# A change to a kernel

A Trainium2 kernel in raw Bass. Each change is traced through the code before it is run; then its result is given, and at the end why.

## The inputs

From the reference program:

~~~python
kernel_name = 'mk_gnn_resnorm_d2_gnn_r8_15daa0'
~~~

The reference program's inputs, by name, type and shape:

~~~text
x: float32 [12500, 256]
src: int32 [200000]
dst: int32 [200000]
edge_weight: float32 [200000]
L0_gnn_U: float32 [4, 256, 16]
L0_gnn_Dmat: float32 [256, 256]
L0_gnn_head_w: float32 [4]
L1_gnn_W_l: float32 [256, 256]
L1_gnn_b_l: float32 [256]
L1_gnn_W_r: float32 [256, 256]
~~~

## The kernel

This version passes the check below. Parts that the changes do not touch are left out, as marked.

~~~python
from contextlib import ExitStack
import concourse.bass as bass
from concourse import mybir
P = 128
ALU = mybir.AluOpType
ACT = mybir.ActivationFunctionType
AX_X = mybir.AxisListType.X
F32 = mybir.dt.float32
I32 = mybir.dt.int32
U32 = mybir.dt.uint32
ETA, LAM = 0.5, 0.1
STEP = ETA * LAM
MIX = 0.5
LOWEST = -1.0e38
OUT_OF_RANGE = float(1 << 20)
def wait(engine, semaphore, count):
    if not isinstance(count, int) or count > 0:
        engine.wait_ge(semaphore, count)
def rounds(engine, n, body):
    body(0)
    with engine.Fori(1, n) as i:
        body(i)
def gnn_kernel(nc, x, src, dst, U, Dmat, head_w, W_l, b_l, W_r, out):
    N, D = x.shape
    E, = src.shape
    H, _, R = U.shape
    F = H * R
    KD = D // P
    NB = -(-N // P)
    GB = 7
    NG = NB // GB
    GN = GB * P
    NP = NB * P
    TAIL = N - (NB - 1) * P
    C = 34
    NCH = 46
    COLS = C * NCH
    EP = COLS * P
    ELAST = E - COLS * (P - 1)
    ROW = F + 2 * H
    FW = 64
    NF = E // FW
    NK = -(-NF // FW)
    FTAIL = NF - (NK - 1) * FW
    S1 = 3
    LOOK = S1 * C
    assert NG * GB == NB and NG % 2 == 0 and NCH % 2 == 0 and NG < NCH // S1 and 0 < ELAST <= COLS and NF * FW == E
    assert E <= EP and D == 2 * P
    zu_rows = nc.dram_tensor("zu_rows", (NP, F), F32, kind="Internal").ap()
    z_at_start = nc.dram_tensor("z_at_start", (EP, F), F32, kind="Internal").ap()
    rows0 = nc.dram_tensor("rows0", (EP, ROW), F32, kind="Internal").ap()
    x1 = nc.dram_tensor("x1", (NP, D), F32, kind="Internal").ap()
    rows1 = nc.dram_tensor("rows1", (EP, D), F32, kind="Internal").ap()
    own = [nc.dram_tensor(f"own{k}", (NP, D), F32, kind="Internal").ap() for k in range(2)]
    residual = [nc.dram_tensor(f"residual{k}", (NP, D), F32, kind="Internal").ap() for k in range(2)]
    with ExitStack() as ctx:
        def sb(name, shape, dt=F32):
            return ctx.enter_context(nc.sbuf_tensor("sb_" + name, shape, dt))
        def bank(name):
            return ctx.enter_context(nc.psum_tensor("ps_" + name, [P, 512], F32))
        def sem(name):
            return ctx.enter_context(nc.semaphore(name))
        def sems(name, n):
            return [sem(f"{name}{i}") for i in range(n)]
        big = sb("big", [P, S1 * C * D])
        slot1 = [big[:, s * C * D:(s + 1) * C * D].rearrange("p (c f) -> p c f", f=D) for s in range(S1)]
        at = [0]
        def in_big(words):
            at[0] += words
            assert at[0] <= S1 * C * D
            return big[:, at[0] - words:at[0]]
# ... lines 72 to 80 left out
        row0 = [rows0_words[:, s * C * ROW:(s + 1) * C * ROW].rearrange("p (c f) -> p c f", f=ROW) for s in range(2)]
        col_i = rows0_words[:, 0:COLS].bitcast(I32)
        same, ends = (rows0_words[:, k * COLS:(k + 1) * COLS] for k in (1, 2))
        Wraw = in_big(2 * KD * D).rearrange("p (w k n) -> p w k n", w=2, k=KD)
        Dm = in_big(KD * D).rearrange("p (k n) -> p k n", k=KD)
        DtD = in_big(KD * D).rearrange("p (k n) -> p k n", k=KD)
        yg = [big[:, s * GB * D:(s + 1) * GB * D].rearrange("p (b f) -> p b f", f=D) for s in range(2)]
        aggn = [big[:, 2 * GB * D + s * GB * F:2 * GB * D + (s + 1) * GB * F].rearrange("p (b f) -> p b f", f=F)
                for s in range(2)]
        xg = [sb(f"xg{s}", [P, GB, D])[:, :, :] for s in range(2)]
        hg = [sb(f"hg{s}", [P, GB, D])[:, :, :] for s in range(2)]
        ng1 = [sb(f"ng{s}", [P, GB, D])[:, :, :] for s in range(2)]
        ng0 = [n.rearrange("p b f -> p (b f)")[:, 0:GB * ROW].rearrange("p (b f) -> p b f", f=ROW) for n in ng1]
        tileT = [sb(f"tileT{s}", [P, 4 * P]) for s in range(2)]
        src_i = sb("src_i", [P, COLS + LOOK], I32)
        keep = sb("keep", [P, COLS])
        scratch = sb("scratch", [P, 1536])
        ident = sb("ident", [P, P])
        shift = sb("shift", [P, P])
        wrap = sb("wrap", [P, P])
# ... lines 101 to 105 left out
        part_i = sb("part_i", [P, 1], I32)
        part = sb("part", [P, 1])
        Uc = sb("Uc", [P, KD, F])
        M = sb("M", [P, KD, D])
        G = sb("G", [F, D])
        WT = sb("WT", [P, 2, KD, D])
# ... lines 112 to 125 left out
        inv = sb("inv", [P, NB])
# ... lines 127 to 140 left out
        rec = sb("rec", [P, GB, H])
        stats = [sb(f"stats{s}", [P, GB, 6]) for s in range(2)]
        mv = [sb(f"mv{s}", [P, GB, 2]) for s in range(2)]
        rstd = [sb(f"rstd{s}", [P, GB]) for s in range(2)]
        shiftm = [sb(f"shiftm{s}", [P, GB]) for s in range(2)]
        zhead = sb("zhead", [P, F])
        got = scratch[:, 0:D]
        T = [bank("T0"), bank("T1")]
        O = [bank("O0"), bank("O1")]
        B = [bank("B0"), bank("B1")]
        Q = [bank("Q0"), bank("Q1")]
        pads_set = sem("pads_set"); zero_set = sem("zero_set"); fences_loaded = sem("fences_loaded"); edges_loaded = sem("edges_loaded")
        weights_loaded = sem("weights_loaded"); iotas_done = sem("iotas_done"); consts_done = sem("consts_done")
        zero_filled = sems("zero_filled", 2)
        ZERO_FIRST = NCH // 2 - NG
        xg_loaded = sems("xg_loaded", 2); xg_used = sems("xg_used", 2)
        xt_made = sem("xt_made"); xt_copied = sem("xt_copied"); zu_made = sem("zu_made"); zu_copied = sem("zu_copied")
        zu_stored = sem("zu_stored"); dve_step = sem("dve_step")
        hot_made = sems("hot_made", 2); hot_used = sems("hot_used", 2); picked_used = sems("picked_used", 2)
        hot_begun = sem("hot_begun"); compared = sem("compared"); counted = sem("counted")
        rows_known = sem("rows_known"); found_rows = sem("found_rows"); first_known = sem("first_known")
# ... lines 162 to 176 left out
        def slot_sems(name):
            return [sems(f"{name}{layer}_", 2) for layer in range(2)]
        n_gathered = slot_sems("n_gathered"); n_loaded = slot_sems("n_loaded"); n_stored = slot_sems("n_stored")
        agg_step = sem("agg_step"); n_idx = sems("n_idx", 2); n_scaled = sem("n_scaled"); n_turned = sems("n_turned", 2)
        n_copied = sems("n_copied", 2); n_made = sems("n_made", 2); n_taken = sems("n_taken", 2)
        n_summed = sems("n_summed", 2); n_stats = sems("n_stats", 2); n_mv = sems("n_mv", 2)
# ... lines 183 to 185 left out
        DA = 15
        NW = 9
        gate = sem("gate")
        block = ctx.enter_context(nc.Block())
        def edge_cols(dram, c):
            return dram.rearrange("(p c) f -> p c f", p=P)[:, bass.ds(c * C, C), :]
        def blocks(dram, g, first_block, n):
            return dram[bass.ds((g * GB + first_block) * P, n * P), :].rearrange("(b p) f -> p b f", p=P)
        def node_group(dram, g):
            return blocks(dram, g, 0, GB)
        @block.sync
        def _(sp):
# ... lines 198 to 228 left out
            def load_group(to, dram, g, done, rows=P):
                sp.dma_start(to[:, 0:GB - 1, :], blocks(dram, g, 0, GB - 1)).then_inc(done, 16)
                sp.dma_start(to[0:rows, GB - 1, :], dram[bass.ds((g * GB + GB - 1) * P, rows), :]
                             ).then_inc(done, 16)
            def store_group(dram, frm, g, done, rows=P):
                sp.dma_start(blocks(dram, g, 0, GB - 1), frm[:, 0:GB - 1, :]).then_inc(done, 16)
                sp.dma_start(dram[bass.ds((g * GB + GB - 1) * P, rows), :], frm[0:rows, GB - 1, :]
                             ).then_inc(done, 16)
            def load_x(i, s, rows=P):
                wait(sp, xg_used[s], i)
                load_group(xg[s], x, 2 * i + s, xg_loaded[s], rows)
            def store_zu(i, s):
                sp.wait_ge(zu_copied, 2 * i + s + 1)
                sp.dma_start(node_group(zu_rows, 2 * i + s), zu[:, bass.ds((2 * i + s) * GB, GB), :]
                             ).then_inc(zu_stored, 16)
# ... lines 244 to 255 left out
            def bg_load(layer, g, rows=P):
                wait(sp, bg_done[layer], g)
                load_group(xg[0], x if layer == 0 else x1, g, bg_loaded[layer], rows)
            def bg_store(layer, g):
                sp.wait_ge(bg_done[layer], g + 1)
                sp.dma_start(node_group(own[layer], g), hg[0]).then_inc(bg_stored[layer], 16)
                sp.dma_start(node_group(residual[layer], g), hg[1]).then_inc(bg_stored[layer], 16)
            sp.wait_ge(z_scattered, 16 * NB)
            sp.wait_ge(zcar_loaded, 16)
            def load_zd(i):
                for s in range(2):
                    wait(sp, zd_used[s], i)
                    sp.dma_start(zd[s], edge_cols(z_at_start, 2 * i + s)).then_inc(zd_loaded[s], 16)
            load_zd(0)
# ... lines 270 to 273 left out
                bg_load(0, i)
            load_zd(NG - 1)
            bg_store(0, NG - 2)
            bg_load(0, NG - 1, rows=TAIL)
            load_zd(NG)
            bg_store(0, NG - 1)
            with sp.Fori(NG + 1, NCH // 2) as i:
                load_zd(i)
            def node_in(layer, i, s):
                wait(sp, n_summed[layer], GB * (2 * i + s - 1))
                sp.dma_start(yg[s], node_group(own[layer], 2 * i + s)).then_inc(n_loaded[layer][s], 16)
                sp.dma_start(xg[s], node_group(residual[layer], 2 * i + s)).then_inc(n_loaded[layer][s], 16)
            def node_out(layer, i, s, rows=P):
                sp.wait_ge(n_normed[layer], 2 * i + s + 1)
                store_group(x1 if layer == 0 else out, hg[s], 2 * i + s, n_stored[layer][s], rows)
            def node_phase(layer):
                sp.wait_ge(bg_stored[layer], 32 * NG)
                for s in range(2):
                    node_in(layer, 0, s)
                with sp.Fori(1, NG // 2) as i:
                    for s in range(2):
                        node_in(layer, i, s)
                        node_out(layer, i - 1, s)
                node_out(layer, NG // 2 - 1, 0)
                node_out(layer, NG // 2 - 1, 1, rows=P if layer == 0 else TAIL)
            sp.wait_ge(mend_dve, DA)
            node_phase(0)
            for s in range(2):
                sp.wait_ge(n_stored[0][s], 32 * (NG // 2))
            def store_rows1(i, s):
                sp.wait_ge(car1_saved, S1 * i + s + 2)
                sp.dma_start(edge_cols(rows1, S1 * i + s), slot1[s]).then_inc(r_stored[s], 16)
# ... lines 306 to 321 left out
        def _(pool):
# ... lines 323 to 338 left out
            def gather(to, table, index, done, limit=None):
                more = {} if limit is None else dict(bounds_check=limit, oob_is_err=False)
                pool.indirect_dma_start(to, None, table, bass.IndirectOffsetOnAxis(ap=index.bitcast(U32), axis=0),
                                        **more).then_inc(done, 16)
# ... lines 343 to 356 left out
            def gather_zs(i):
                for s in range(2):
                    pool.wait_ge(idx_ready[s], i + 1)
                    wait(pool, sums_done[s], i)
                    pool.sem_inc(gate, 1)
                    for j in range(C):
                        gather(zs[s][:, j, :], zu_rows, idx[s][:, j:j + 1], zs_gathered[s])
# ... lines 364 to 368 left out
            pool.wait_ge(mend_dve, DA)
            pool.indirect_dma_start(rows0, bass.IndirectOffsetOnAxis(ap=end_i[:, 0:1].bitcast(U32), axis=0),
                                    got[:, 0:ROW], None, bounds_check=EP - 1, oob_is_err=False
                                    ).then_inc(mend_dma, 16)
            pool.wait_ge(mend_dma, 32)
            def node_gathers(layer):
                def body(i):
                    for s in range(2):
                        g = 2 * i + s
                        pool.wait_ge(n_idx[layer], g + 1)
                        wait(pool, n_scaled if layer == 0 else n_turned[1], g - 1 if layer == 0 else GB * (g - 1))
                        pool.sem_inc(gate, 1)
                        for b in range(GB):
                            to, table = (ng0, rows0) if layer == 0 else (ng1, rows1)
                            gather(to[s][:, b, :], table, nidx[s][:, b:b + 1], n_gathered[layer][s])
                rounds(pool, NG // 2, body)
            node_gathers(0)
            for s in range(2):
                pool.wait_ge(n_stored[0][s], 32 * (NG // 2))
            def gather_rows1(i, s):
                pool.wait_ge(idx1_ready[s], i + 1)
                wait(pool, r_stored[s], 16 * i)
                pool.sem_inc(gate, 1)
                for j in range(C):
                    gather(slot1[s][:, j, :], x1, idx[s][:, j:j + 1], r_gathered[s])
# ... lines 394 to 407 left out
        def _(pe):
            pe.wait_ge(consts_done, 6)
            def pick(i):
                for s in range(2):
                    pe.wait_ge(hot_made[s], i + 1)
                    wait(pe, picked_used[s], i)
                    for b in range(GB):
                        mm = pe.matmul(Q[s][:, b * (FW + 1):(b + 1) * (FW + 1)], onehot[s][:, b * P:(b + 1) * P],
                                       fence[:, :], start=True, stop=True)
                    mm.then_inc(hot_used[s], 1)
            rounds(pe, NG // 2, pick)
            pe.wait_ge(weights_loaded, 16 * NW)
            def project(i):
                for n in range(2 * GB + 1):
# ... lines 422 to 428 left out
                    if n > 0:
                        m, s = n - 1, (n - 1) // GB
                        if m == 0:
                            wait(pe, zu_copied, 2 * i)
                        pe.wait_ge(xt_copied, 2 * GB * i + m + 1)
                        for k in range(KD):
# ... lines 435 to 464 left out
            pe.matmul(Q[0][:, 0:NB], shift[:, :], first[:, 0:NB], start=True, stop=False)
            pe.matmul(Q[0][:, 0:NB], wrap[:, :], first[:, 1:NB + 1], start=False, stop=True).then_inc(next_made, 1)
            def background(layer):
                right_of = M if layer == 0 else WT[:, 1]
                def body(g):
                    pe.wait_ge(bg_loaded[layer], 32 * (g + 1))
                    for b in range(GB + 1):
                        if b < GB:
                            wait(pe, bg_copied[layer], GB * g + max(b - 1, 0))
                            for k in range(KD):
                                mm = pe.transpose(T[b % 2][:, k * P:(k + 1) * P], xg[0][:, b, k * P:(k + 1) * P],
                                                  ident[:, :])
                            mm.then_inc(bg_turned[layer], 1)
                        if b > 0:
                            m = b - 1
                            o = O[m % 2][:, 0:D]
                            wait(pe, bg_out[layer], GB * g + max(m - 1, 0))
                            if layer == 1:
                                pe.matmul(o, ones_row[:, :], bias[:, :], start=True, stop=False)
                            pe.wait_ge(bg_copied[layer], GB * g + m + 1)
                            for k in range(KD):
                                mm = pe.matmul(o, tileT[m % 2][:, k * P:(k + 1) * P], right_of[:, k, :],
                                               start=(layer == 0 and k == 0), stop=(k == KD - 1))
                            mm.then_inc(bg_made[layer], 1)
                rounds(pe, NG, body)
            background(0)
            pe.wait_ge(mend_dve, 5)
            for k in range(4):
                mm = pe.transpose(T[0][0:F, k * P:(k + 1) * P], scratch[:, 512 + k * F:512 + (k + 1) * F], ident[:, :])
            mm.then_inc(mend_pe, 1)
            pe.wait_ge(mend_dve, 10)
            for k in range(3):
                mm = pe.transpose(T[1][:, k * F:(k + 1) * F], scratch[0:F, 1024 + k * (P + 1):1024 + k * (P + 1) + P],
                                  ident[0:F, 0:F])
            mm.then_inc(mend_pe, 1)
            def dense(layer):
                parts = 1 if layer == 0 else KD
                width = F if layer == 0 else P
                def body(i):
                    for n in range(2 * GB + 1):
                        if n < 2 * GB:
                            s, b = n // GB, n % GB
                            if b == 0:
                                pe.wait_ge(n_scaled if layer == 0 else n_gathered[1][s],
                                           2 * i + s + 1 if layer == 0 else 16 * GB * (i + 1))
                                pe.sem_inc(gate, 1)
                            of = aggn[s] if layer == 0 else ng1[s]
                            for k in range(parts):
                                mm = pe.transpose(T[n % 2][0:width, k * P:(k + 1) * P],
                                                  of[:, b, k * width:(k + 1) * width], ident[:, :])
                            mm.then_inc(n_turned[layer], 1)
                        if n > 0:
                            m, s, b = n - 1, (n - 1) // GB, (n - 1) % GB
                            o = O[m % 2][:, 0:D]
                            wait(pe, n_taken[layer], 2 * GB * i + m - 1)
                            if layer == 0:
                                if b == 0:
                                    pe.wait_ge(n_loaded[layer][s], 32 * (i + 1))
                                pe.matmul(o, ident[:, :], yg[s][:, b, :], start=True, stop=False)
                            pe.wait_ge(n_copied[layer], 2 * GB * i + m + 1)
                            for k in range(parts):
                                mm = pe.matmul(o, tileT[m % 2][0:width, k * P:(k + 1) * P],
                                               G[:, :] if layer == 0 else WT[:, 0, k, :],
                                               start=(layer == 1 and k == 0), stop=(k == parts - 1))
                            mm.then_inc(n_made[layer], 1)
                rounds(pe, NG // 2, body)
            dense(0)
            background(1)
            pe.wait_ge(mend_dve, DA + 3)
            for k in range(KD):
                mm = pe.transpose(T[0][:, k * P:(k + 1) * P], scratch[:, 512 + k * P:512 + (k + 1) * P], ident[:, :])
            mm = pe.transpose(T[0][:, KD * P:(KD + 1) * P], scratch[:, 512 + KD * P:512 + (KD + 1) * P], ident[:, :])
            mm.then_inc(mend_pe, 1)
            pe.wait_ge(mend_dve, DA + 7)
            for k in range(KD):
                mm = pe.transpose(T[1][:, k * P:(k + 1) * P], scratch[:, 1024 + k * (P + 1):1024 + k * (P + 1) + P],
                                  ident[:, :])
            mm.then_inc(mend_pe, 1)
            dense(1)
        @block.scalar
        def _(act):
            z_flat = z_at_start.rearrange("(p a) f -> p (a f)", p=P)
            def fill(k, q):
                wait(act, zero_filled[q], 16 * k)
                k = 2 * k + q
                act.dma_start(z_flat[:, bass.ds(k * C * F, C * F)].rearrange("p (a c) -> p a c", a=4),
                              zero[:, :].unsqueeze(1).broadcast_to([P, 4, C * F // 4])).then_inc(zero_filled[q], 16)
            act.wait_ge(zero_set, 1)
            rounds(act, ZERO_FIRST, lambda k: [fill(k, q) for q in range(2)])
            def project(i):
                for s in range(2):
                    for b in range(GB):
                        n = s * GB + b
                        if b in (0, GB // 2):
                            fill(ZERO_FIRST + 2 * i + s, int(b > 0))
                        act.wait_ge(xt_made, 2 * GB * i + n + 1)
                        act.copy(tileT[n % 2][:, 0:KD * P], T[n % 2][:, 0:KD * P]).then_inc(xt_copied, 1)
                    act.sem_inc(xg_used[s], 1)
                    act.wait_ge(zu_made, 2 * i + s + 1)
                    act.copy(zu[:, bass.ds((2 * i + s) * GB, GB), :],
                             B[s][:, 0:GB * F].rearrange("p (b f) -> p b f", f=F)).then_inc(zu_copied, 1)
# ... lines 566 to 569 left out
            for s in range(2):
                act.copy(idx[s][:, :], src_i[:, s * C:(s + 1) * C]).then_inc(idx_ready[s], 1)
            def background(layer, g):
                for b in range(GB + 1):
                    if b < GB:
                        act.wait_ge(bg_turned[layer], GB * g + b + 1)
                        act.copy(tileT[b % 2][:, 0:KD * P], T[b % 2][:, 0:KD * P]).then_inc(bg_copied[layer], 1)
                    if b == 0:
                        wait(act, bg_stored[layer], 32 * g)
                        whole = [t.rearrange("p b f -> p (b f)") for t in (hg[1], xg[0])]
                        if layer == 0:
                            act.activation(whole[0], whole[1], ACT.Identity, bias=neg_step[:, 0:1])
                        else:
                            act.mul(whole[0], whole[1], 2.0)
                    else:
                        act.wait_ge(bg_made[layer], GB * g + b)
                        act.copy(hg[0][:, b - 1, :], O[(b - 1) % 2][:, 0:D]).then_inc(bg_out[layer], 1)
                act.wait_ge(bg_out[layer], GB * (g + 1))
                act.sem_inc(bg_done[layer], 1)
            def weights_of_edges(i, with_background):
                for s in range(2):
                    act.wait_ge(diff_done, 2 * (2 * i + s + 1))
                    act.activation(ex[:, :, :, :].rearrange("p a h c -> p (a h c)"),
                                   ex[:, :, :, :].rearrange("p a h c -> p (a h c)"), ACT.Exp,
                                   scale=1.0 / float(R) ** 0.5).then_inc(exp_done, 1)
                    wait(act, rows0_stored[s], 16 * i)
                    act.copy(row0[s][:, :, F + H:ROW], mx[s][:, :, 1:C + 1].rearrange("p h c -> p c h")
                             ).then_inc(max_stored, 1)
# ... lines 598 to 600 left out
                    act.wait_ge(zs_gathered[s], 16 * C * (i + 1))
                    act.copy(idx[s][:, :], src_i[:, bass.ds((2 * i + s + 2) * C, C)]).then_inc(idx_ready[s], 1)
                    if with_background and s == 0:
                        background(0, i)
# ... lines 605 to 616 left out
            def node_groups(layer):
                width, part = (P, F) if layer == 0 else (KD * P, P)
                def std(i, s):
                    act.wait_ge(n_mv[layer], GB * (2 * i + s + 1))
                    act.activation(rstd[s][:, :], mv[s][:, :, 1], ACT.Sqrt, bias=eps[:, 0:1]
                                   ).then_inc(n_std[layer], 1)
                def norm(i, s, b):
                    if b == 0:
                        act.wait_ge(n_rstd[layer], 2 * i + s + 1)
                    done = act.activation(hg[s][:, b, :], hg[s][:, b, :], ACT.Identity, bias=shiftm[s][:, b:b + 1],
                                          scale=rstd[s][:, b:b + 1])
                    if b == GB - 1:
                        done.then_inc(n_normed[layer], 1)
                def body(i):
                    for s in range(2):
                        before = (i, 0) if s else (i - 1, 1)
                        there = not (isinstance(i, int) and i == 0 and s == 0)
                        for b in range(GB):
                            n = s * GB + b
                            act.wait_ge(n_turned[layer], 2 * GB * i + n + 1)
                            act.copy(tileT[n % 2][0:part, 0:width], T[n % 2][0:part, 0:width]
                                     ).then_inc(n_copied[layer], 1)
                            if there and b == 1:
                                std(*before)
                            if there and b >= 3:
                                norm(*before, b - 3)
                        if there:
                            for b in range(GB - 3, GB):
                                norm(*before, b)
                rounds(act, NG // 2, body)
                std(NG // 2 - 1, 1)
                for b in range(GB):
                    norm(NG // 2 - 1, 1, b)
            node_groups(0)
            rounds(act, NG, lambda g: background(1, g))
            node_groups(1)
        @block.vector
        def _(dve):
            steps = [0]
            def done(ins, which=dve_step):
                steps[0] += 1
                ins.then_inc(dve_step, 1)
                dve.wait_ge(dve_step, steps[0])
            dve.memset(zero[:, :], 0.0).then_inc(zero_set, 1)
# ... lines 661 to 683 left out
            def make_hot(i, s):
                g = 2 * i + s
                wait(dve, hot_used[s], i)
                dve.tensor_scalar(onehot[s], count[0:NK, :], hi[:, bass.ds(g, 1)], None, ALU.is_gt
                                  ).then_inc(hot_begun, 1)
                dve.wait_ge(hot_begun, g + 1)
                dve.scalar_tensor_tensor(out=onehot[s], in0=count[0:NK, :], scalar=lo[:, bass.ds(g, 1)],
                                         in1=onehot[s], op0=ALU.is_gt, op1=ALU.subtract).then_inc(hot_made[s], 1)
            def count_fences(i, s):
                g = 2 * i + s
                dve.wait_ge(hot_used[s], i + 1)
                q = Q[s][:, 0:GB * (FW + 1)].rearrange("p (b j) -> p b j", j=FW + 1)
                less = scratch[:, 0:GB * FW].rearrange("p (b j) -> p b j", j=FW)
                who = node[:, bass.ds(g * GB, GB)].unsqueeze(2).broadcast_to([P, GB, FW])
                wait(dve, counted, g)
                dve.tensor_tensor(less, q[:, :, 0:FW], who, ALU.is_lt).then_inc(compared, 1)
                dve.tensor_copy(fbase[:, bass.ds(g * GB, GB)], q[:, :, FW]).then_inc(picked_used[s], 1)
                dve.wait_ge(compared, g + 1)
                dve.tensor_reduce(fcount[:, bass.ds(g * GB, GB)], less, AX_X, ALU.add).then_inc(counted, 1)
            make_hot(0, 0)
            make_hot(0, 1)
# ... lines 705 to 733 left out
            for w in range(2):
                dve.wait_ge(w_pe, 3 + w)
                dve.tensor_copy(WT[:, w, :, :].rearrange("p k n -> p (k n)"), O[0][:, :]).then_inc(w_dve, 1)
            done(dve.scalar_tensor_tensor(out=M[:, :, :].rearrange("p k n -> p (k n)"), in0=O[1][:, :], scalar=-1.0,
                                          in1=Dm[:, :, :].rearrange("p k n -> p (k n)"), op0=ALU.mult, op1=ALU.add))
# ... lines 739 to 741 left out
            for k in range(KD):
                dve.scalar_tensor_tensor(out=M[:, k, k * P:(k + 1) * P], in0=ident[:, :], scalar=MIX,
                                         in1=M[:, k, k * P:(k + 1) * P], op0=ALU.mult, op1=ALU.add
                                         ).then_inc(w_dve, 1)
            dve.tensor_scalar(hws[:, 1:2], part[0:F, :], 1.0 / COLS, None, ALU.mult).then_inc(w_dve, 1)
            dve.wait_ge(w_dve, 6)
            done(dve.tensor_reduce(hws[:, 2:3], hw[:, 0, :], AX_X, ALU.max))
# ... lines 749 to 782 left out
            def edge_chunks(i):
                for s in range(2):
# ... lines 785 to 787 left out
                    dve.wait_ge(zd_loaded[s], 16 * (i + 1))
                    wait(dve, zcar_saved, c)
                    dve.scalar_tensor_tensor(out=zd[s][:, 0, :], in0=zcar[:, :], scalar=kp0, in1=zd[s][:, 0, :],
                                             op0=ALU.mult, op1=ALU.add).then_inc(zd_begun, 1)
# ... lines 792 to 794 left out
                    for f in range(F):
                        ins = dve.tensor_tensor_scan(zd[s][:, :, f], kp, zd[s][:, :, f], 0.0, ALU.mult, ALU.add)
                    ins.then_inc(zd_filled, 1)
                    dve.wait_ge(zd_filled, c + 1)
                    dve.tensor_copy(zcar[:, :], zd[s][:, C - 1, :]).then_inc(zcar_saved, 1)
# ... lines 800 to 808 left out
                    dve.wait_ge(mcar_done, c + 1)
                    wait(dve, max_stored, c)
                    for h in range(H):
                        ins = dve.tensor_tensor_scan(mx[s][:, h, 1:C + 1], kneg[:, :], logit[:, h, :],
                                                     mx[s][:, h, 0:1], ALU.add, ALU.max)
                    ins.then_inc(max_done, 1)
                    dve.wait_ge(max_done, c + 1)
                    dve.tensor_tensor(ex[:, 0, :, :], mx[s][:, :, 0:C], kneg[:, :].unsqueeze(1).broadcast_to([P, H, C]),
# ... lines 817 to 825 left out
                    dve.tensor_tensor(zs4, zs4, wide, ALU.mult).then_inc(weighted, 1)
                    wait(dve, scar_saved, c)
                    dve.tensor_tensor(zhead[:, :].rearrange("p (h r) -> p h r", r=R),
                                      scar[:, 0:F].rearrange("p (h r) -> p h r", r=R),
                                      ex[:, 0, :, 0:1].broadcast_to([P, H, R]), ALU.mult).then_inc(head_made, 1)
                    wait(dve, rows0_stored[s], 16 * i)
                    for h in range(H):
                        dve.tensor_tensor_scan(row0[s][:, :, F + h], ex[:, 0, h, :], ex[:, 1, h, :],
# ... lines 834 to 838 left out
                    for f in range(F):
                        ins = dve.tensor_tensor_scan(row0[s][:, :, f], ex[:, 0, f // R, :], zs[s][:, :, f],
                                                     0.0, ALU.mult, ALU.add)
                    ins.then_inc(sums_done[s], 1)
                    dve.wait_ge(sums_done[s], i + 1)
                    dve.tensor_copy(scar[:, :], row0[s][:, C - 1, 0:F + H]).then_inc(scar_saved, 1)
            rounds(dve, NCH // 2, edge_chunks)
            m = [0]
            def mend(ins):
                m[0] += 1
                ins.then_inc(mend_dve, 1)
                dve.wait_ge(mend_dve, m[0])
            lastrow = row0[1][:, C - 1, :]
# ... lines 852 to 855 left out
            def over_heads(ap):
                return ap.unsqueeze(2).broadcast_to([P, H, R])
# ... lines 858 to 904 left out
            def first_indices(layer):
                for s in range(2):
                    dve.tensor_copy(nidx[s][:, :], last_i[:, s * GB:(s + 1) * GB]).then_inc(n_idx[layer], 1)
            def next_indices(layer, i, s):
                dve.wait_ge(n_gathered[layer][s], 16 * GB * (i + 1))
                dve.tensor_copy(nidx[s][:, :], last_i[:, bass.ds((2 * i + s + 2) * GB, GB)]
                                ).then_inc(n_idx[layer], 1)
            def scale(i, s):
                g = 2 * i + s
                next_indices(0, i, s)
                wait(dve, n_scaled, g)
                dve.tensor_scalar(rec[:, :, :], ng0[s][:, :, F:F + H], 1e-16, None, ALU.add).then_inc(agg_step, 1)
                dve.wait_ge(agg_step, 3 * g + 1)
                dve.reciprocal(rec[:, :, :], rec[:, :, :]).then_inc(agg_step, 1)
                dve.wait_ge(agg_step, 3 * g + 2)
                dve.tensor_tensor(rec[:, :, :], rec[:, :, :],
                                  filled[:, bass.ds(g * GB, GB)].unsqueeze(2).broadcast_to([P, GB, H]), ALU.mult
                                  ).then_inc(agg_step, 1)
                dve.wait_ge(agg_step, 3 * g + 3)
                wait(dve, n_turned[0], GB * (g - 1))
                dve.tensor_tensor(aggn[s].rearrange("p b (h r) -> p b h r", r=R),
                                  ng0[s][:, :, 0:F].rearrange("p b (h r) -> p b h r", r=R),
                                  rec[:, :, :].unsqueeze(3).broadcast_to([P, GB, H, R]), ALU.mult
                                  ).then_inc(n_scaled, 1)
            def finish_stats(layer, i, s):
                dve.wait_ge(n_std[layer], 2 * i + s + 1)
                dve.reciprocal(rstd[s][:, :], rstd[s][:, :]).then_inc(n_inv[layer], 1)
                dve.wait_ge(n_inv[layer], 2 * i + s + 1)
                dve.scalar_tensor_tensor(out=shiftm[s][:, :], in0=mv[s][:, :, 0], scalar=-1.0, in1=rstd[s][:, :],
                                         op0=ALU.mult, op1=ALU.mult).then_inc(n_rstd[layer], 1)
            def combine(layer, i, s):
                g = 2 * i + s
                before = (i, 0) if s else (i - 1, 1)
                there = not (isinstance(i, int) and i == 0 and s == 0)
                dve.wait_ge(n_loaded[layer][s], 32 * (i + 1))
                wait(dve, n_stored[layer][s], 32 * i)
                for b in range(GB + 2):
                    if b < GB:
                        dve.wait_ge(n_made[layer], GB * g + b + 1)
                        o = O[(s * GB + b) % 2][:, 0:D]
                        if layer == 0:
                            dve.scalar_tensor_tensor(out=hg[s][:, b, :], in0=o, scalar=STEP, in1=xg[s][:, b, :],
                                                     op0=ALU.max, op1=ALU.add).then_inc(n_taken[0], 1)
                        else:
                            dve.scalar_tensor_tensor(out=yg[s][:, b, :], in0=o, scalar=inv[:, bass.ds(g * GB + b, 1)],
                                                     in1=yg[s][:, b, :], op0=ALU.mult, op1=ALU.add
                                                     ).then_inc(n_taken[1], 1)
                    if 1 <= b <= GB:
                        if layer == 1:
                            dve.wait_ge(n_taken[1], GB * g + b)
                            dve.scalar_tensor_tensor(out=hg[s][:, b - 1, :], in0=yg[s][:, b - 1, :], scalar=0.0,
                                                     in1=xg[s][:, b - 1, :], op0=ALU.max, op1=ALU.add
                                                     ).then_inc(n_summed[1], 1)
                    if b == 2 and there:
                        finish_stats(layer, *before)
                    if b >= 2:
                        dve.wait_ge(n_taken[0] if layer == 0 else n_summed[1], GB * g + b - 1)
                        dve.bn_stats(stats[s][:, b - 2, :], hg[s][:, b - 2, :]).then_inc(n_stats[layer], 1)
                dve.wait_ge(n_stats[layer], GB * (g + 1))
                if layer == 0:
                    dve.sem_inc(n_summed[0], GB)
                else:
                    dve.sem_inc(gate, 1)
                for b in range(GB):
                    dve.bn_aggr(mv[s][:, b, :], stats[s][:, b, :]).then_inc(n_mv[layer], 1)
            first_indices(0)
            scale(0, 0)
            scale(0, 1)
            combine(0, 0, 0)
            with dve.Fori(1, NG // 2) as i:
# ... lines 975 to 984 left out
            def scan_rows(i, s):
# ... lines 986 to 989 left out
                dve.scalar_tensor_tensor(out=slot1[s][:, 0, :], in0=car, scalar=keep[:, bass.ds(c * C, 1)],
                                         in1=slot1[s][:, 0, :], op0=ALU.mult, op1=ALU.add).then_inc(car1_added, 1)
                dve.tensor_copy(idx[s][:, :], src_i[:, bass.ds((c + S1) * C, C)]).then_inc(idx1_ready[s], 1)
                dve.wait_ge(car1_added, c + 1)
                for f in range(D):
                    ins = dve.tensor_tensor_scan(slot1[s][:, :, f], kp, slot1[s][:, :, f], 0.0, ALU.mult, ALU.add)
                ins.then_inc(r_scanned[s], 1)
                dve.wait_ge(r_scanned[s], i + 1)
                dve.tensor_copy(car, slot1[s][:, C - 1, :]).then_inc(car1_saved, 1)
# ... lines 999 to 1030 left out
_INS = ['x', 'src', 'dst', 'L0_gnn_U', 'L0_gnn_Dmat', 'L0_gnn_head_w', 'L1_gnn_W_l', 'L1_gnn_b_l', 'L1_gnn_W_r']
def kernel(**inputs):
# ... lines 1033 to 1039 left out
    for name in _INS:
        a = _np.ascontiguousarray(inputs[name])
        arrays[f"in_{name}_dram"] = a
        args.append(nc.dram_tensor(f"in_{name}_dram", a.shape, _mybir.dt.from_np(a.dtype), kind="ExternalInput").ap())
    args.append(nc.dram_tensor("out_dram", inputs["x"].shape, _mybir.dt.float32, kind="ExternalOutput").ap())
# ... lines 1045 to 1048 left out
~~~

## The check

Each version is built for the chip and then run in the instruction-level simulator with its race detector on. The run must end, and the outputs must be finite and agree with the reference within bounds. A version can fail by a data race, a semaphore race, a deadlock, NaN or inf, wrong values, a read of memory that it has not written, or a refusal by the build. The simulator fills memory that was never written with NaN and refuses most reads of bytes that still belong to an earlier tile.

## Change 1, to the kernel above

~~~diff
--- before.py
+++ after.py
@@ -30,6 +30,8 @@
     GB = 7
     NG = NB // GB
     GN = GB * P
+    NQ = -(-GB // 2)
+    PAIRS = [range(2 * q, min(2 * q + 2, GB)) for q in range(NQ)]
     NP = NB * P
     TAIL = N - (NB - 1) * P
     C = 34
@@ -87,6 +89,8 @@
         yg = [big[:, s * GB * D:(s + 1) * GB * D].rearrange("p (b f) -> p b f", f=D) for s in range(2)]
         aggn = [big[:, 2 * GB * D + s * GB * F:2 * GB * D + (s + 1) * GB * F].rearrange("p (b f) -> p b f", f=F)
                 for s in range(2)]
+        turned = [big[:, 2 * GB * (D + F) + q * 2 * D:2 * GB * (D + F) + (q + 1) * 2 * D].rearrange(
+            "p (j f) -> p j f", f=D) for q in range(NQ)]
         xg = [sb(f"xg{s}", [P, GB, D])[:, :, :] for s in range(2)]
         hg = [sb(f"hg{s}", [P, GB, D])[:, :, :] for s in range(2)]
         ng1 = [sb(f"ng{s}", [P, GB, D])[:, :, :] for s in range(2)]
@@ -149,6 +153,8 @@
         O = [bank("O0"), bank("O1")]
         B = [bank("B0"), bank("B1")]
         Q = [bank("Q0"), bank("Q1")]
+        T_of = [t[:, :].rearrange("p (j f) -> p j f", f=D) for t in T + Q]
+        O_of = [t[:, :].rearrange("p (j f) -> p j f", f=D) for t in O + B]
         pads_set = sem("pads_set"); zero_set = sem("zero_set"); fences_loaded = sem("fences_loaded"); edges_loaded = sem("edges_loaded")
         weights_loaded = sem("weights_loaded"); iotas_done = sem("iotas_done"); consts_done = sem("consts_done")
         zero_filled = sems("zero_filled", 2)
@@ -280,8 +286,10 @@
             with sp.Fori(NG + 1, NCH // 2) as i:
                 load_zd(i)
             def node_in(layer, i, s):
-                wait(sp, n_summed[layer], GB * (2 * i + s - 1))
+                wait(sp, n_made[0] if layer == 0 else n_summed[1], NQ * (2 * i + s - 1))
                 sp.dma_start(yg[s], node_group(own[layer], 2 * i + s)).then_inc(n_loaded[layer][s], 16)
+                if layer == 0:
+                    wait(sp, n_summed[0], NQ * (2 * i + s - 1))
                 sp.dma_start(xg[s], node_group(residual[layer], 2 * i + s)).then_inc(n_loaded[layer][s], 16)
             def node_out(layer, i, s, rows=P):
                 sp.wait_ge(n_normed[layer], 2 * i + s + 1)
@@ -376,7 +384,7 @@
                     for s in range(2):
                         g = 2 * i + s
                         pool.wait_ge(n_idx[layer], g + 1)
-                        wait(pool, n_scaled if layer == 0 else n_turned[1], g - 1 if layer == 0 else GB * (g - 1))
+                        wait(pool, n_scaled if layer == 0 else n_turned[1], g - 1 if layer == 0 else NQ * (g - 1))
                         pool.sem_inc(gate, 1)
                         for b in range(GB):
                             to, table = (ng0, rows0) if layer == 0 else (ng1, rows1)
@@ -501,32 +509,35 @@
                 parts = 1 if layer == 0 else KD
                 width = F if layer == 0 else P
                 def body(i):
-                    for n in range(2 * GB + 1):
-                        if n < 2 * GB:
-                            s, b = n // GB, n % GB
-                            if b == 0:
-                                pe.wait_ge(n_scaled if layer == 0 else n_gathered[1][s],
-                                           2 * i + s + 1 if layer == 0 else 16 * GB * (i + 1))
+                    for s in range(2):
+                        g = 2 * i + s
+                        pe.wait_ge(n_scaled if layer == 0 else n_gathered[1][s],
+                                   g + 1 if layer == 0 else 16 * GB * (i + 1))
+                        for q in range(NQ + 1):
+                            if q < NQ:
+                                wait(pe, n_copied[layer], NQ * (g - 1) + q + 1)
                                 pe.sem_inc(gate, 1)
-                            of = aggn[s] if layer == 0 else ng1[s]
-                            for k in range(parts):
-                                mm = pe.transpose(T[n % 2][0:width, k * P:(k + 1) * P],
-                                                  of[:, b, k * width:(k + 1) * width], ident[:, :])
-                            mm.then_inc(n_turned[layer], 1)
-                        if n > 0:
-                            m, s, b = n - 1, (n - 1) // GB, (n - 1) % GB
-                            o = O[m % 2][:, 0:D]
-                            wait(pe, n_taken[layer], 2 * GB * i + m - 1)
-                            if layer == 0:
-                                if b == 0:
+                                of = aggn[s] if layer == 0 else ng1[s]
+                                for j, b in enumerate(PAIRS[q]):
+                                    for k in range(parts):
+                                        mm = pe.transpose(T_of[q][0:width, j, k * P:(k + 1) * P],
+                                                          of[:, b, k * width:(k + 1) * width], ident[:, :])
+                                mm.then_inc(n_turned[layer], 1)
+                            if q > 0:
+                                m = q - 1
+                                wait(pe, n_taken[layer], NQ * (g - 1) + m + 1)
+                                if layer == 0 and m == 0:
                                     pe.wait_ge(n_loaded[layer][s], 32 * (i + 1))
-                                pe.matmul(o, ident[:, :], yg[s][:, b, :], start=True, stop=False)
-                            pe.wait_ge(n_copied[layer], 2 * GB * i + m + 1)
-                            for k in range(parts):
-                                mm = pe.matmul(o, tileT[m % 2][0:width, k * P:(k + 1) * P],
-                                               G[:, :] if layer == 0 else WT[:, 0, k, :],
-                                               start=(layer == 1 and k == 0), stop=(k == parts - 1))
-                            mm.then_inc(n_made[layer], 1)
+                                pe.wait_ge(n_copied[layer], NQ * g + m + 1)
+                                for j, b in enumerate(PAIRS[m]):
+                                    if layer == 0:
+                                        pe.matmul(O_of[m][:, j, :], ident[:, :], yg[s][:, b, :],
+                                                  start=True, stop=False)
+                                    for k in range(parts):
+                                        mm = pe.matmul(O_of[m][:, j, :], turned[m][0:width, j, k * P:(k + 1) * P],
+                                                       G[:, :] if layer == 0 else WT[:, 0, k, :],
+                                                       start=(layer == 1 and k == 0), stop=(k == parts - 1))
+                                mm.then_inc(n_made[layer], 1)
                 rounds(pe, NG // 2, body)
             dense(0)
             background(1)
@@ -629,24 +640,24 @@
                         done.then_inc(n_normed[layer], 1)
                 def body(i):
                     for s in range(2):
-                        before = (i, 0) if s else (i - 1, 1)
-                        there = not (isinstance(i, int) and i == 0 and s == 0)
-                        for b in range(GB):
-                            n = s * GB + b
-                            act.wait_ge(n_turned[layer], 2 * GB * i + n + 1)
-                            act.copy(tileT[n % 2][0:part, 0:width], T[n % 2][0:part, 0:width]
+                        g = 2 * i + s
+                        there = not isinstance(i, int) or i > 0
+                        if there:
+                            std(i - 1, s)
+                        for q in range(NQ):
+                            act.wait_ge(n_turned[layer], NQ * g + q + 1)
+                            wait(act, n_made[layer], NQ * (g - 1) + q + 1)
+                            n = len(PAIRS[q])
+                            act.copy(turned[q][0:part, 0:n, 0:width], T_of[q][0:part, 0:n, 0:width]
                                      ).then_inc(n_copied[layer], 1)
-                            if there and b == 1:
-                                std(*before)
-                            if there and b >= 3:
-                                norm(*before, b - 3)
                         if there:
-                            for b in range(GB - 3, GB):
-                                norm(*before, b)
+                            for b in range(GB):
+                                norm(i - 1, s, b)
                 rounds(act, NG // 2, body)
-                std(NG // 2 - 1, 1)
-                for b in range(GB):
-                    norm(NG // 2 - 1, 1, b)
+                for s in range(2):
+                    std(NG // 2 - 1, s)
+                    for b in range(GB):
+                        norm(NG // 2 - 1, s, b)
             node_groups(0)
             rounds(act, NG, lambda g: background(1, g))
             node_groups(1)
@@ -921,7 +932,7 @@
                                   filled[:, bass.ds(g * GB, GB)].unsqueeze(2).broadcast_to([P, GB, H]), ALU.mult
                                   ).then_inc(agg_step, 1)
                 dve.wait_ge(agg_step, 3 * g + 3)
-                wait(dve, n_turned[0], GB * (g - 1))
+                wait(dve, n_turned[0], NQ * (g - 1))
                 dve.tensor_tensor(aggn[s].rearrange("p b (h r) -> p b h r", r=R),
                                   ng0[s][:, :, 0:F].rearrange("p b (h r) -> p b h r", r=R),
                                   rec[:, :, :].unsqueeze(3).broadcast_to([P, GB, H, R]), ALU.mult
@@ -938,31 +949,33 @@
                 there = not (isinstance(i, int) and i == 0 and s == 0)
                 dve.wait_ge(n_loaded[layer][s], 32 * (i + 1))
                 wait(dve, n_stored[layer][s], 32 * i)
-                for b in range(GB + 2):
-                    if b < GB:
-                        dve.wait_ge(n_made[layer], GB * g + b + 1)
-                        o = O[(s * GB + b) % 2][:, 0:D]
+                for q in range(NQ + 1):
+                    if q < NQ:
+                        dve.wait_ge(n_made[layer], NQ * g + q + 1)
+                        pair = slice(2 * q, 2 * q + len(PAIRS[q]))
                         if layer == 0:
-                            dve.scalar_tensor_tensor(out=hg[s][:, b, :], in0=o, scalar=STEP, in1=xg[s][:, b, :],
-                                                     op0=ALU.max, op1=ALU.add).then_inc(n_taken[0], 1)
+                            dve.scalar_tensor_tensor(out=hg[s][:, pair, :], in0=O_of[q][:, 0:len(PAIRS[q]), :],
+                                                     scalar=STEP, in1=xg[s][:, pair, :], op0=ALU.max, op1=ALU.add
+                                                     ).then_inc(n_taken[0], 1)
                         else:
-                            dve.scalar_tensor_tensor(out=yg[s][:, b, :], in0=o, scalar=inv[:, bass.ds(g * GB + b, 1)],
-                                                     in1=yg[s][:, b, :], op0=ALU.mult, op1=ALU.add
-                                                     ).then_inc(n_taken[1], 1)
-                    if 1 <= b <= GB:
-                        if layer == 1:
-                            dve.wait_ge(n_taken[1], GB * g + b)
-                            dve.scalar_tensor_tensor(out=hg[s][:, b - 1, :], in0=yg[s][:, b - 1, :], scalar=0.0,
-                                                     in1=xg[s][:, b - 1, :], op0=ALU.max, op1=ALU.add
+                            for j, b in enumerate(PAIRS[q]):
+                                ins = dve.scalar_tensor_tensor(out=yg[s][:, b, :], in0=O_of[q][:, j, :],
+                                                               scalar=inv[:, bass.ds(g * GB + b, 1)],
+                                                               in1=yg[s][:, b, :], op0=ALU.mult, op1=ALU.add)
+                            ins.then_inc(n_taken[1], 1)
+                            dve.wait_ge(n_taken[1], NQ * g + q + 1)
+                            dve.scalar_tensor_tensor(out=hg[s][:, pair, :], in0=yg[s][:, pair, :], scalar=0.0,
+                                                     in1=xg[s][:, pair, :], op0=ALU.max, op1=ALU.add
                                                      ).then_inc(n_summed[1], 1)
-                    if b == 2 and there:
+                    if q == 1 and there:
                         finish_stats(layer, *before)
-                    if b >= 2:
-                        dve.wait_ge(n_taken[0] if layer == 0 else n_summed[1], GB * g + b - 1)
-                        dve.bn_stats(stats[s][:, b - 2, :], hg[s][:, b - 2, :]).then_inc(n_stats[layer], 1)
+                    if q > 0:
+                        dve.wait_ge(n_taken[0] if layer == 0 else n_summed[1], NQ * g + q)
+                        for b in PAIRS[q - 1]:
+                            dve.bn_stats(stats[s][:, b, :], hg[s][:, b, :]).then_inc(n_stats[layer], 1)
                 dve.wait_ge(n_stats[layer], GB * (g + 1))
                 if layer == 0:
-                    dve.sem_inc(n_summed[0], GB)
+                    dve.sem_inc(n_summed[0], NQ)
                 else:
                     dve.sem_inc(gate, 1)
                 for b in range(GB):
~~~

### Trace

1. Hunks in order.
- `NQ = 4`, `PAIRS` = (0,1), (2,3), (4,5), (6).
- `turned[q]`: four 512-word slices of `big` after `aggn`.
- `T_of` = T0, T1, Q0, Q1; `O_of` = O0, O1, B0, B1, each as [P,2,256].
- `node_in`: the layer 0 `yg` load now waits on `n_made[0]`, `xg` on `n_summed[0]`, in units of NQ.
- Pool gather wait: `NQ * (g - 1)` of `n_turned[1]`.
- PE `dense`: pair loop with new `n_copied` and `n_taken` waits.
- ACT: pair copies into `turned`; `std` and `norm` move to two groups behind.
- DVE: `scale` wait, `combine` over pairs, `n_summed[0]` raised by NQ.

2. Space and shape. The assertion `D == 2 * P` gives D = 256. Since `B[s][:, 0:GB * F]` fits 512 words, F is at most 73. `turned` ends at 14*(256+73)+2048 = 6654 words at most, below 3*34*256 = 26112. A bank is 512 fp32, so [P,2,256] fits exactly. Each matmul output is 256 columns inside one bank.

3. Who else owns `big` words beyond the old `aggn` end? Edge-phase buffers live there; lines 72 to 80 are left out. The first layer 0 `turned` write follows `n_turned`, which follows `n_scaled`, which follows `next_indices`' wait on the row gathers. Those gathers follow `pool.wait_ge(mend_dma, 32)` and DVE's mending. The edge phase is over by then. In layer 1 the chain is `n_turned[1]` after `n_gathered[1]`, a gather of `rows1` filled from `slot1`. The waits on `r_stored` before it are in left-out lines, and the data dependence on `rows1` is old.

4. Are Q and B free? DVE reads Q0 and Q1 for fences and next rows before `scale`, and PE's first transpose waits for `n_scaled`. B was evacuated by ACT in `project`; the first write to B0 is at m=2 after `n_copied`, a later ACT instruction. No old reader is left on these banks.

5. PSUM flags. In layer 0, for b=0: the identity matmul `start=True, stop=False` into half j=0, then the G matmul accumulates. Only afterwards does j=1 start and clear the bank's bits. The Trainium skill (PSUM page) says `first_mm` clears bits over the whole bank but not data; the j=0 sum is complete, so it survives. Layer 1 runs k=0 start, k=1 accumulate, per half. No two sums are open together.

6. Reuse of T banks. PE waits `NQ*(g-1)+q+1` of `n_copied`. g=0: values -3..0, skipped. g=1: 1..4, the copy of group 0's pair q. g=2 (i=1,s=0): 5..8. Each is exactly the copy of the same bank's prior contents. PE writes T_of[q+1] while ACT reads T_of[q], in different banks.

7. Reuse of O banks and `turned`. PE made pair m waits `n_taken` to `NQ*(g-1)+m+1`, the DVE read of the same bank. ACT's copy waits `n_made` at the same count, the matmul that last read `turned[q]`. The copy's own data comes with `n_turned >= NQ*g+q+1`. Pair 3 has one block: the slice is 0:1 in the copy, the matmul and `combine`, so unwritten half words are never read.

8. SBUF inputs. For `yg[s]` at g=2, SP waits `n_made[0] >= 4`, which is group 0's last pair. In layer 0 only PE reads `yg`. Then `xg` waits `n_summed[0] >= 4`, raised after `n_stats >= 7`, whose bn_stats followed all `n_taken`. In layer 1 both wait on `n_summed[1]`, 4 per group, raised by the instruction reading `yg` and `xg`. Pool's `ng1` reuse at g=2 waits `n_turned[1] >= 4`, right; `scale`'s `aggn` wait is the same.

9. Can `n_loaded` be met by mixed increments, now that `yg` of group g+2 may start before DVE passes `n_loaded >= 32*(i+1)`? The issue needs group g made, and PE at m=0 of group g waited for the full `32 * (i + 1)`. Hence both earlier loads were complete before the new increments. The DMA page warns against two transfers filling one count; here the earlier pair is complete first, so the threshold keeps its meaning.

10. Does the later `std`/`norm` form a cycle? `combine(g)` at q=1 waits `n_std >= g`, which ACT does at the start of group g+1. ACT reaches it after copies of g and norm(g-2). Copies of g need PE's transposes of g, interleaved with made(g), which need `n_taken` of g-1, not of g. norm(g-2) needs `n_rstd >= g-1`, set inside `combine(g-1)`. `combine(g)` is not needed, so this link does not close.

11. `combine(g)` first waits for the store of g-2. That needs norm(g-2), at the end of ACT group g, hence all of PE's group g. PE there needs `n_scaled >= g+1` and `n_loaded` of g. SP issues node_in(g) before node_out(g-2), and node_in needs only group g-2 finished. `scale(0)` and `scale(1)` precede `combine(0)`; lines 975 to 984 are left out, but the unchanged call order already had to supply `scale(g)` before `combine(g)` could receive `n_made`. First real case g=2: ACT std(0), copies of 2, norm(0), SP stores 0, DVE starts combine(2). It moves.

12. Tail. ACT's last body normalises group NG-3. Then std(NG-2) meets `n_mv`, the final `combine` passes q=1, its `n_rstd` reaches NG-1, norm(NG-2) runs, and std(NG-1) waits for the final bn_aggr. The last `finish_stats` call lies in left-out lines and is unchanged. SP's tail stores follow the same order.

13. Statistics buffers. `shiftm[s]` for g is rewritten in `combine(g+1)`; norm(g-2) read it before `n_normed`, its store, and `combine(g)`'s `n_stored` wait. `mv[s]` is rewritten at the end of combine(g); std(g-2) was awaited by combine(g-1). `rstd[s]` is rewritten by ACT after DVE's earlier `n_rstd`.

14. DVE pairs, layer 1. Two `yg` writes, only the last incrementing, then a wait and a read of both. The VectorE page says a same-engine read needs a semaphore; `dve.wait_ge(n_taken[1], NQ * g + q + 1)` supplies it, and this queue is strict FIFO, so the first write is earlier still. bn_stats waits `NQ*g+q`, pair q-1. Each operation has one PSUM input, with 3-D patterns; ACT writes SBUF. These operands are legal.

15. Handover to `background(1)`. It writes T0 and O0 with no `n_taken` wait. Its `bg_loaded[1]` wait covers a load of `x1`, which follows `sp.wait_ge(n_stored[0][s], ...)`, so every norm and every DVE read of O is done. `dense(1)` starts after mending and gathers; its first O write follows `n_copied[1]`, after ACT's background copies.

16. Weighing. No fault follows from the printed lines. The riskiest new access is ACT's pair copy into `turned[q]`, closed by `wait(act, n_made[layer], NQ * (g - 1) + q + 1)`; the riskiest wait is the store before `combine`, closed by steps 10 and 11. What remains are unseen `big` owners and the hidden DVE loop. The forecast is a pass.

Verdict before the run: it passes the check (chance of passing: 80 in 100).

### Result

The version passed the check.

## Why change 1 passed

A near version failed with a data race:

~~~text
PsumBankConflict: PSUM bank conflict (core 0): Activation READ(ps_T0) and the earlier PE WRITE(ps_T0) both use PSUM bank 0, partitions 0-31, and nothing orders them: the earlier instruction is PE instruction #911 and engine Activation is only synchronized with PE instructions through #910.
Prior Instruction I-3007 :  PE Matmult out=[dt.float32@ps_T0_set+256:[[512, 64], [1, 128]]] in=[dt.float32@sb_ident_set:[[128, 128], [1, 128]], dt.float32@sb_big_set+3648:[[26112, 128], [1, 64]]] start_tensor_calc=True stop_tensor_calc=True is_transpose=True tile_size=(128, 64) tile_position=(0, 0)  update:S[n_turned0]++1
[cut]
~~~

From that version to this one (the hunks that bear on the fault; 4 others are left out):

~~~diff
--- before.py
+++ after.py
@@ -31,4 +31,6 @@
     NG = NB // GB
     GN = GB * P
+    NQ = -(-GB // 2)
+    PAIRS = [range(2 * q, min(2 * q + 2, GB)) for q in range(NQ)]
     NP = NB * P
     TAIL = N - (NB - 1) * P
@@ -151,6 +154,6 @@
         B = [bank("B0"), bank("B1")]
         Q = [bank("Q0"), bank("Q1")]
-        T_of = [(T + Q)[b // 2][:, b % 2 * D:(b % 2 + 1) * D] for b in range(GB)]
-        O_of = [(O + B)[b // 2][:, b % 2 * D:(b % 2 + 1) * D] for b in range(GB)]
+        T_of = [t[:, :].rearrange("p (j f) -> p j f", f=D) for t in T + Q]
+        O_of = [t[:, :].rearrange("p (j f) -> p j f", f=D) for t in O + B]
         pads_set = sem("pads_set"); zero_set = sem("zero_set"); fences_loaded = sem("fences_loaded"); edges_loaded = sem("edges_loaded")
         weights_loaded = sem("weights_loaded"); iotas_done = sem("iotas_done"); consts_done = sem("consts_done")
@@ -511,25 +514,28 @@
                         pe.wait_ge(n_scaled if layer == 0 else n_gathered[1][s],
                                    g + 1 if layer == 0 else 16 * GB * (i + 1))
-                        pe.sem_inc(gate, 1)
-                        for b in range(GB + 2):
-                            if b < GB:
-                                wait(pe, n_copied[layer], GB * (g - 1) + b + 1)
+                        for q in range(NQ + 1):
+                            if q < NQ:
+                                wait(pe, n_copied[layer], NQ * (g - 1) + q + 1)
+                                pe.sem_inc(gate, 1)
                                 of = aggn[s] if layer == 0 else ng1[s]
-                                for k in range(parts):
-                                    mm = pe.transpose(T_of[b][0:width, k * P:(k + 1) * P],
-                                                      of[:, b, k * width:(k + 1) * width], ident[:, :])
+                                for j, b in enumerate(PAIRS[q]):
+                                    for k in range(parts):
+                                        mm = pe.transpose(T_of[q][0:width, j, k * P:(k + 1) * P],
+                                                          of[:, b, k * width:(k + 1) * width], ident[:, :])
                                 mm.then_inc(n_turned[layer], 1)
-                            if b >= 2:
-                                m = b - 2
-                                wait(pe, n_taken[layer], GB * (g - 1) + m + 1)
-                                if layer == 0:
-                                    if m == 0:
-                                        pe.wait_ge(n_loaded[layer][s], 32 * (i + 1))
-                                    pe.matmul(O_of[m], ident[:, :], yg[s][:, m, :], start=True, stop=False)
-                                pe.wait_ge(n_copied[layer], GB * g + m + 1)
-                                for k in range(parts):
-                                    mm = pe.matmul(O_of[m], turned[m][0:width, k * P:(k + 1) * P],
-                                                   G[:, :] if layer == 0 else WT[:, 0, k, :],
-                                                   start=(layer == 1 and k == 0), stop=(k == parts - 1))
+                            if q > 0:
+                                m = q - 1
+                                wait(pe, n_taken[layer], NQ * (g - 1) + m + 1)
+                                if layer == 0 and m == 0:
+                                    pe.wait_ge(n_loaded[layer][s], 32 * (i + 1))
+                                pe.wait_ge(n_copied[layer], NQ * g + m + 1)
+                                for j, b in enumerate(PAIRS[m]):
+                                    if layer == 0:
+                                        pe.matmul(O_of[m][:, j, :], ident[:, :], yg[s][:, b, :],
+                                                  start=True, stop=False)
+                                    for k in range(parts):
+                                        mm = pe.matmul(O_of[m][:, j, :], turned[m][0:width, j, k * P:(k + 1) * P],
+                                                       G[:, :] if layer == 0 else WT[:, 0, k, :],
+                                                       start=(layer == 1 and k == 0), stop=(k == parts - 1))
                                 mm.then_inc(n_made[layer], 1)
                 rounds(pe, NG // 2, body)
@@ -637,15 +643,14 @@
                         g = 2 * i + s
                         there = not isinstance(i, int) or i > 0
-                        for b in range(GB):
-                            act.wait_ge(n_turned[layer], GB * g + b + 1)
-                            wait(act, n_made[layer], GB * (g - 1) + b + 1)
-                            act.copy(turned[b][0:part, 0:width], T_of[b][0:part, 0:width]
+                        if there:
+                            std(i - 1, s)
+                        for q in range(NQ):
+                            act.wait_ge(n_turned[layer], NQ * g + q + 1)
+                            wait(act, n_made[layer], NQ * (g - 1) + q + 1)
+                            n = len(PAIRS[q])
+                            act.copy(turned[q][0:part, 0:n, 0:width], T_of[q][0:part, 0:n, 0:width]
                                      ).then_inc(n_copied[layer], 1)
-                            if there and b == 1:
-                                std(i - 1, s)
-                            if there and b >= 3:
-                                norm(i - 1, s, b - 3)
                         if there:
-                            for b in range(GB - 3, GB):
+                            for b in range(GB):
                                 norm(i - 1, s, b)
                 rounds(act, NG // 2, body)
@@ -945,29 +950,31 @@
                 dve.wait_ge(n_loaded[layer][s], 32 * (i + 1))
                 wait(dve, n_stored[layer][s], 32 * i)
-                for b in range(GB + 2):
-                    if b < GB:
-                        dve.wait_ge(n_made[layer], GB * g + b + 1)
-                        o = O_of[b]
+                for q in range(NQ + 1):
+                    if q < NQ:
+                        dve.wait_ge(n_made[layer], NQ * g + q + 1)
+                        pair = slice(2 * q, 2 * q + len(PAIRS[q]))
                         if layer == 0:
-                            dve.scalar_tensor_tensor(out=hg[s][:, b, :], in0=o, scalar=STEP, in1=xg[s][:, b, :],
-                                                     op0=ALU.max, op1=ALU.add).then_inc(n_taken[0], 1)
+                            dve.scalar_tensor_tensor(out=hg[s][:, pair, :], in0=O_of[q][:, 0:len(PAIRS[q]), :],
+                                                     scalar=STEP, in1=xg[s][:, pair, :], op0=ALU.max, op1=ALU.add
+                                                     ).then_inc(n_taken[0], 1)
                         else:
-                            dve.scalar_tensor_tensor(out=yg[s][:, b, :], in0=o, scalar=inv[:, bass.ds(g * GB + b, 1)],
-                                                     in1=yg[s][:, b, :], op0=ALU.mult, op1=ALU.add
-                                                     ).then_inc(n_taken[1], 1)
-                    if 1 <= b <= GB:
-                        if layer == 1:
-                            dve.wait_ge(n_taken[1], GB * g + b)
-                            dve.scalar_tensor_tensor(out=hg[s][:, b - 1, :], in0=yg[s][:, b - 1, :], scalar=0.0,
-                                                     in1=xg[s][:, b - 1, :], op0=ALU.max, op1=ALU.add
+                            for j, b in enumerate(PAIRS[q]):
+                                ins = dve.scalar_tensor_tensor(out=yg[s][:, b, :], in0=O_of[q][:, j, :],
+                                                               scalar=inv[:, bass.ds(g * GB + b, 1)],
+                                                               in1=yg[s][:, b, :], op0=ALU.mult, op1=ALU.add)
+                            ins.then_inc(n_taken[1], 1)
+                            dve.wait_ge(n_taken[1], NQ * g + q + 1)
+                            dve.scalar_tensor_tensor(out=hg[s][:, pair, :], in0=yg[s][:, pair, :], scalar=0.0,
+                                                     in1=xg[s][:, pair, :], op0=ALU.max, op1=ALU.add
                                                      ).then_inc(n_summed[1], 1)
-                    if b == 2 and there:
+                    if q == 1 and there:
                         finish_stats(layer, *before)
-                    if b >= 2:
-                        dve.wait_ge(n_taken[0] if layer == 0 else n_summed[1], GB * g + b - 1)
-                        dve.bn_stats(stats[s][:, b - 2, :], hg[s][:, b - 2, :]).then_inc(n_stats[layer], 1)
+                    if q > 0:
+                        dve.wait_ge(n_taken[0] if layer == 0 else n_summed[1], NQ * g + q)
+                        for b in PAIRS[q - 1]:
+                            dve.bn_stats(stats[s][:, b, :], hg[s][:, b, :]).then_inc(n_stats[layer], 1)
                 dve.wait_ge(n_stats[layer], GB * (g + 1))
                 if layer == 0:
-                    dve.sem_inc(n_summed[0], GB)
+                    dve.sem_inc(n_summed[0], NQ)
                 else:
                     dve.sem_inc(gate, 1)
~~~

The easiest place to break is a PSUM bank that holds two blocks while PE fills it and another engine drains it. `T_of` and `O_of` put blocks 2q and 2q+1 in one bank. Here PE runs both blocks of `PAIRS[q]` before `mm.then_inc(n_turned[layer], 1)`, and ACT waits for `NQ * g + q + 1`, so its copy starts when no write to that bank is outstanding. PE's next transposes go to another bank, and the bank is refilled only after `wait(pe, n_copied[layer], NQ * (g - 1) + q + 1)`. `n_made` and `n_taken` guard the `O_of` banks the same way.

The near version incremented `n_turned` per block. ACT's wait `GB * g + b + 1` for block 0 passed after PE #910, while PE #911 wrote `ps_T0_set+256`, the other half. Its input `sb_big_set+3648` is 3584 + 64, block 1 of `aggn[0]`. The message names both engines, the bank and the write; that the read is block 0's copy is likely. Disjoint columns did not help.

The message states the rule per bank and partitions. The PSUM page agrees: two engines on one bank and quadrant collide, even at disjoint columns. On a chip the near version would risk `PSUM_COLLISION` and wrong data (not run).

The trace in hindsight. Step 6 decided it: ACT reads `T_of[q]` while PE writes `T_of[q+1]`, "in different banks". Step 7 closes the refill of `O_of` and `turned`. The near version failed at exactly the bank sharing that step 6 tests, though the trace ranked the `turned` copy and the store wait as riskier. Two steps overstate a detail, without effect on the verdict. Step 11 says that norm(g-2) needs all of PE's group g, but ACT's copies of g need only its transposes, and the matmuls of its last two pairs come after the last transpose. Step 14 says that each operation has one PSUM input, but the layer 1 write of `hg` reads only `yg` and `xg` in SBUF, so the true statement is at most one. The recount gives at most 6654 of 26112 words, waits -3..0, 1..4 and 5..8, and NG-3 for the last body. Steps 3, 4, 11, 12 and 15 lean partly on left-out lines: other owners of `big`, the readers of Q, the DVE loop and the late loads. The pass settles these doubts for the simulator only.

To carry over. When blocks are packed two to a PSUM bank, check that the producer's increment comes after the last write to the whole bank and that the refill waits for the reader of that bank; disjoint columns do not separate two engines.
